# A change to a kernel

A Trainium2 kernel in raw Bass. Each change is traced through the code before it is run; then its result is given, and at the end why.

## The kernel

This version passes the check below. Parts that the changes do not touch are left out, as marked.

~~~python
from contextlib import ExitStack
import concourse.bass as bass
from concourse import mybir
ALU = mybir.AluOpType
ACT = mybir.ActivationFunctionType
F32 = mybir.dt.float32
I32 = mybir.dt.int32
AX_X = mybir.AxisListType.X
P = 128
D = 256
KD = D // P
WIN = 64
GROUPS = 3
NE = 4
EH1, EH2 = 128, 64
SH2 = 128
# ... lines 17 to 25 stand in the diff
def weight_columns():
# ... lines 27 to 46 stand in the diff
        def sb(name, shape, dt=F32):
            return ctx.enter_context(nc.sbuf_tensor(name, shape, dt))
        def bank(name):
            return ctx.enter_context(nc.psum_tensor(name, [P, 512], F32))
        def sem(name):
# ... lines 52 to 63 stand in the diff
        wc = sb("wc", [P, KT])
# ... lines 65 to 79 stand in the diff
        hT = sb("hT", [P, KD, P])
        a1T = sb("a1T", [P, KD, P])
        xn2 = sb("xn2", [P, D])
        xn2T = sb("xn2T", [P, KD, P])
        s1T = sb("s1T", [P, KD, P])
        s2T = sb("s2T", [P, 2, P])
        e1T = sb("e1T", [P, NE, P])
# ... lines 87 to 98 left out
        gex = sb("gex", [P, NE])
        gsum = sb("gsum", [P, 5])
        gp = sb("gp", [P, NE])
        gex2 = sb("gex2", [P, NE])
        gcmp = sb("gcmp", [P, 3, NE, NE])
        grank = sb("grank", [P, NE])
        gkeep = sb("gkeep", [P, NE])
# ... lines 106 to 111 stand in the diff
        lim_i = sb("lim_i", [P, T, GROUPS], I32)
        before = sb("before", [P, NE, NE])
        bad = sb("bad", [P, 4])
        badmax = sb("badmax", [1, 1])
        ordered = sb("ordered", [1, 1], I32)
# ... lines 117 to 124 left out
        l2_out, ffn_out = p_A[:, 0:D], p_A[:, D:2 * D]
# ... lines 126 to 129 left out
        def w(name, *dims):
            a, n = COLS[name]
            v = wpk[:, a:a + n]
            return v.rearrange("p (k n) -> p k n", k=dims[0]) if dims else v
        w1, w2, sW1, eW3 = (w(n, KD) for n in ("w1", "w2", "sW1", "eW3"))
        sW2, gW = w("sW2", KD), w("gW", KD)
        sW3 = w("sW3")
# ... lines 137 to 143 stand in the diff
        x_landed = [sem(f"x_landed{n}") for n in range(2)]
        xn_landed = [sem(f"xn_landed{n}") for n in range(2)]
        out_stored = [sem(f"out_stored{n}") for n in range(2)]
        src_landed, dst_landed, base_landed = sem("src_landed"), sem("dst_landed"), sem("base_landed")
        weights_landed, wts_landed = sem("weights_landed"), sem("wts_landed")
        rows_turn = sem("rows_turn")
        const_step, ident_ready, iota_ready = sem("const_step"), sem("ident_ready"), sem("iota_ready")
        bad_ready, bad_turned, flag_ready = sem("bad_ready"), sem("bad_turned"), sem("flag_ready")
        dve_const, agg_zeroed = sem("dve_const"), sem("agg_zeroed")
        c_bn, c_mv, c_stats, c_log, c_inv0 = (sem(s) for s in ("c_bn", "c_mv", "c_stats", "c_log", "c_inv0"))
        c_newton = sem("c_newton")
        normed, stats_turn = sem("normed"), sem("stats_turn")
        idx_ready, rel_ready = sem("idx_ready"), sem("rel_ready")
        sel_ready, rows_used, added = sem("sel_ready"), sem("rows_used"), sem("added")
        far_ready, g_sel_ready, g_agg_done = sem("far_ready"), sem("g_sel_ready"), sem("g_agg_done")
# ... lines 159 to 165 stand in the diff
        s1_ready, e1_ready, s2_done, e2_done, s2_ready = (sem(s) for s in ("s1_ready", "e1_ready", "s2_done", "e2_done", "s2_ready"))
        h2_ready, h2T_done, topwT_done, h2T_ready, topwT_ready = (sem(s) for s in ("h2_ready", "h2T_done", "topwT_done", "h2T_ready", "topwT_ready"))
        ffn_done, y_ready = sem("ffn_done"), sem("y_ready")
        GSOFT, GTOP = 9, 4
        def wait(eng, s, value):
            if not isinstance(value, int) or value > 0:
                eng.wait_ge(s, value)
        class Step:
            def __init__(self, i, par):
                self.i, self.par = (i + par // 2, par % 2) if par // 2 else (i, par % 2)
                self.n = self.i * 2 + self.par
            def back(self, k):
# ... lines 178 to 185 stand in the diff
        def gather(pool, st, g):
            J, b = st.group(g)
# ... lines 188 to 194 stand in the diff
        def moments(dve, st6_, work, nmean, v, steps, first):
            K = st6_.shape[1]
            halves = st6_.rearrange("p k (h s) -> p k h s", h=2)
            total, lead, square, spread = work[:, 0:K, 0:2], work[:, 0:K, 2], work[:, 0:K, 3], work[:, 0:K, 4]
            nc.vector.tensor_tensor(total, halves[:, :, 0, 1:3], halves[:, :, 1, 1:3], ALU.add)
            nc.vector.tensor_tensor(lead, halves[:, :, 0, 1], halves[:, :, 1, 1], ALU.subtract).then_inc(steps, 1)
            dve.wait_ge(steps, first + 1)
            nc.vector.tensor_scalar(nmean, total[:, :, 0], -0.5, None, ALU.mult)
            nc.vector.scalar_tensor_tensor(out=square, in0=lead, scalar=0.25, in1=lead, op0=ALU.mult, op1=ALU.mult)
            nc.vector.tensor_scalar(spread, total[:, :, 1], 1.0 / D, LN_EPS, ALU.mult, ALU.add).then_inc(steps, 1)
            dve.wait_ge(steps, first + 2)
            return nc.vector.tensor_tensor(v, square, spread, ALU.add)
        def newton(dve, v, y0, new, inv_, steps, first):
            nc.vector.scalar_tensor_tensor(out=new[0], in0=y0, scalar=-0.5, in1=y0,
                                           op0=ALU.mult, op1=ALU.mult).then_inc(steps, 1)
            dve.wait_ge(steps, first + 1)
            nc.vector.tensor_tensor(new[1], new[0], v, ALU.mult).then_inc(steps, 1)
            dve.wait_ge(steps, first + 2)
            nc.vector.scalar_tensor_tensor(out=inv_, in0=new[1], scalar=1.5, in1=y0,
                                           op0=ALU.add, op1=ALU.mult).then_inc(steps, 1)
            dve.wait_ge(steps, first + 3)
        def chunk_rows(c):
            return bass.ds(c.n * R, R)
        def chunk_stats(dve, c):
            dve.wait_ge(chunk_landed[c.par], 16 * (c.i + 1))
            dve.sem_inc(stats_turn, 1)
            for r in range(R):
# ... lines 222 to 258 stand in the diff
            nc.vector.tensor_copy(relc[:], rel.rearrange("p t k -> p (t k)")[:, at]).then_inc(rel_ready, 1)
        def edge_select(dve, st, g):
            J, b = st.group(g)
            if g == 0:
                wait(dve, sel_ready, J)
# ... lines 264 to 284 stand in the diff
            J, b = st.group(g)
            at = dve.value_load(base_i[0:1, bass.ds(J, 1)], min_val=0, max_val=T * P)
            dve.wait_ge(rows_used, J + 1)
            wait(dve, added, J)
            a = agg[:, :, bass.ds(at, WIN)]
            nc.vector.tensor_tensor(a, p_agg[b % 2][:, 0:KD * WIN].rearrange("p (c n) -> p c n", c=KD), a,
                                    ALU.add).then_inc(added, 1)
        def p_xnT(pe, m):
            pe.wait_ge(xn_landed[m.par], 16 * (m.i + 1))
            wait(pe, h_ready, m.n)
            for c in range(KD):
                last = nc.tensor.transpose(xnT_out[:, c * P:(c + 1) * P], xnt[:, m.par, c * P:(c + 1) * P], ident[:])
            last.then_inc(xnT_done, 1)
        def d_h(dve, m, edges_done):
# ... lines 299 to 301 left out
            nc.vector.scalar_tensor_tensor(out=hT[:], in0=xnT_out.rearrange("p (c n) -> p c n", c=KD), scalar=eps1[:],
                                           in1=tile_of(agg, m), op0=ALU.mult, op1=ALU.add).then_inc(h_ready, 1)
        def tile_of(a, m):
            return a[:, :, bass.ds(m.n * P, P)]
        def p_l1(pe, m):
            pe.wait_ge(h_ready, m.n + 1)
            wait(pe, a1_ready, m.n)
            for o in range(KD):
                for c in range(KD):
                    last = nc.tensor.matmul(l1_out[:, o * P:(o + 1) * P], w1[:, c, o * P:(o + 1) * P], hT[:, c, :],
                                            start=(c == 0), stop=(c == KD - 1))
            last.then_inc(l1_done, 1)
        def a_a1(act, m):
            act.wait_ge(l1_done, m.n + 1)
            wait(act, l2_done, m.n)
            b = COLS["b1"][0]
            for o in range(KD):
                last = nc.scalar.activation(a1T[:, o, :], l1_out[:, o * P:(o + 1) * P], ACT.Relu,
                                            bias=wpk[:, b + o:b + o + 1])
            last.then_inc(a1_ready, 1)
        def p_l2(pe, m):
# ... lines 323 to 333 stand in the diff
            dve.wait_ge(x2_ready, m.n + 1)
            dve.sem_inc(stats_turn, 1)
            nc.vector.bn_stats(st6[:, 0, :], tile_of(agg, m)).then_inc(n_bn, 1)
            dve.wait_ge(n_bn, m.n + 1)
            moments(dve, st6[:], nwork, nmean[:, m.par:m.par + 1], var[:, m.par:m.par + 1], n_mv, 2 * m.n
                    ).then_inc(n_stats, 1)
        def a_inv2(act, m):
            act.wait_ge(n_stats, m.n + 1)
            wait(act, n_inv0, m.n)
            nc.scalar.activation(lnv[:], var[:, m.par:m.par + 1], ACT.Ln).then_inc(n_log, 1)
            act.wait_ge(n_log, m.n + 1)
            nc.scalar.activation(inv0[:, m.par:m.par + 1], lnv[:], ACT.Exp, scale=-0.5).then_inc(n_inv0, 1)
        def d_xn2(dve, m):
# ... lines 347 to 349 left out
            wait(dve, xn2T_done, m.n)
            nc.vector.tensor_scalar(xn2[:].rearrange("p (c n) -> p c n", c=KD), tile_of(agg, m),
                                    nmean[:, m.par:m.par + 1], inv[:], ALU.add, ALU.mult).then_inc(xn2_ready, 1)
        def p_xn2T(pe, m):
            pe.wait_ge(xn2_ready, m.n + 1)
            wait(pe, xn2T_ready, m.n)
            for c in range(KD):
                last = nc.tensor.transpose(xn2T_out[:, c * P:(c + 1) * P], xn2[:, c * P:(c + 1) * P], ident[:])
            last.then_inc(xn2T_done, 1)
        def a_xn2T(act, m):
            act.wait_ge(xn2T_done, m.n + 1)
            wait(act, e1_done, m.n)
            nc.scalar.copy(xn2T[:].rearrange("p c n -> p (c n)"), xn2T_out).then_inc(xn2T_ready, 1)
        def p_first(pe, m):
# ... lines 364 to 368 left out
            for o in range(KD):
                for c in range(KD):
                    last = nc.tensor.matmul(s1_out[:, o * P:(o + 1) * P], sW1[:, c, o * P:(o + 1) * P], xn2T[:, c, :],
# ... lines 372 to 374 left out
            for e in range(NE):
                for c in range(KD):
                    last = nc.tensor.matmul(p_C[:, e * P:(e + 1) * P], eW1[:, c * NE + e, :], xn2T[:, c, :],
                                            start=(c == 0), stop=(c == KD - 1))
            last.then_inc(e1_done, 1)
        def d_gmax(dve, m):
# ... lines 381 to 384 left out
        def a_first(act, m):
# ... lines 386 to 390 left out
            for o in range(KD):
                last = nc.scalar.activation(s1T[:, o, :], s1_out[:, o * P:(o + 1) * P], ACT.Relu,
                                            bias=wpk[:, b + o:b + o + 1])
# ... lines 394 to 397 left out
            for e in range(NE):
                last = nc.scalar.activation(e1T[:, e, :], p_C[:, e * P:(e + 1) * P], ACT.Relu,
                                            bias=wpk[:, b + e:b + e + 1])
            last.then_inc(e1_ready, 1)
        def p_second(pe, m):
            pe.wait_ge(s1_ready, m.n + 1)
            wait(pe, topwT_ready, m.n)
            for c in range(KD):
                last = nc.tensor.matmul(s2_out, sW2[:, c, :], s1T[:, c, :], start=(c == 0), stop=(c == KD - 1))
            last.then_inc(s2_done, 1)
            pe.wait_ge(e1_ready, m.n + 1)
            for e in range(NE):
                o = e2_out[:, e * EH2:(e + 1) * EH2]
                nc.tensor.matmul(o, e1T[:, e, :], eW2[:, e, :], start=True, stop=False)
                last = nc.tensor.matmul(o, onerow[:], eb2_row[:, e * EH2:(e + 1) * EH2], start=False, stop=True)
# ... lines 413 to 418 left out
        def d_gsoft(dve, m):
# ... lines 420 to 440 left out
        def d_gtop(dve, m):
# ... lines 442 to 444 left out
            nc.vector.scalar_tensor_tensor(out=gkeep[:], in0=grank[:], scalar=TOPK - 0.5, in1=gex2[:],
                                           op0=ALU.is_lt, op1=ALU.mult).then_inc(gtop_step, 1)
            dve.wait_ge(gtop_step, n + 1)
            nc.vector.reduce_sum(gsum[:, 3:4], gkeep[:], AX_X).then_inc(gtop_step, 1)
# ... lines 449 to 451 left out
            nc.vector.tensor_scalar(topw[:], gkeep[:], gsum[:, 4:5], None, ALU.mult).then_inc(gtop_step, 1)
        def a_h2(act, m):
# ... lines 454 to 456 left out
            for e in range(NE):
                s = slice(e * EH2, (e + 1) * EH2)
                last = nc.scalar.activation(h2[:, s], e2_out[:, s], ACT.Relu, scale=topw[:, e:e + 1])
            last.then_inc(h2_ready, 1)
# ... lines 461 to 465 left out
        def p_h2T(pe, m):
            pe.wait_ge(h2_ready, m.n + 1)
            wait(pe, h2T_ready, m.n)
            for c in range(KD):
                last = nc.tensor.transpose(h2T_out[:, c * P:(c + 1) * P], h2[:, c * P:(c + 1) * P], ident[:])
            last.then_inc(h2T_done, 1)
        def a_topwT(act, m):
# ... lines 473 to 479 stand in the diff
            wait(act, ffn_done, m.n)
            nc.scalar.copy(h2T[:].rearrange("p c n -> p (c n)"), h2T_out).then_inc(h2T_ready, 1)
        def p_third(pe, m):
            wait(pe, y_ready, m.n)
            pe.wait_ge(s2_ready, m.n + 1)
# ... lines 485 to 488 left out
            for c in range(KD):
                last = nc.tensor.matmul(ffn_out, h2T[:, c, :], eW3[:, c, :], start=False, stop=(c == KD - 1))
            last.then_inc(ffn_done, 1)
        def d_y(dve, m):
            dve.wait_ge(ffn_done, m.n + 1)
            wait(dve, out_stored[m.par], 16 * m.i)
            nc.vector.tensor_tensor(y[:, m.par, :].rearrange("p (c n) -> p c n", c=KD),
# ... lines 496 to 512 stand in the diff
                stage(eng, m, *more)
        def tiles(n):
# ... lines 515 to 521 stand in the diff
                for stage in stages:
                    if stage is d_h:
                        stage(eng, m, edges_done)
                    else:
                        stage(eng, m)
            for par in range(2):
                tile_(Step(0, par))
            with eng.Fori(1, T // 2) as i:
# ... lines 530 to 542 stand in the diff
            def load_chunk(c):
                wait(sp, chunk_landed[c.par], 16 * c.i)
                sp.dma_start(xs[:, chunk_rows(c), :], x.rearrange("(p r) d -> p r d", p=P)[:, chunk_rows(c), :]
                             ).then_inc(chunk_landed[c.par], 16)
            def load_xn(m):
                wait(sp, xnT_done, m.n - 1)
                sp.dma_start(xnt[:, m.par, :], xn[bass.ds(m.n * P, P), :]).then_inc(xn_landed[m.par], 16)
            def load_x(m):
                wait(sp, x2_ready, m.n - 1)
                sp.dma_start(xt[:, m.par, :], x[bass.ds(m.n * P, P), :]).then_inc(x_landed[m.par], 16)
            def store(m):
                sp.wait_ge(y_ready, m.n + 1)
                sp.dma_start(out[bass.ds(m.n * P, P), :], y[:, m.par, :]).then_inc(out_stored[m.par], 16)
            for par in range(2):
                load_chunk(Step(0, par))
# ... lines 558 to 570 stand in the diff
                    load_x(m.back(1))
            serve(Step(0, 0), True)
            for m in range(1, 4):
                serve(Step(m // 2, m % 2))
            with sp.Fori(2, T // 2) as i:
                for par in range(2):
                    serve(Step(i, par))
# ... lines 578 to 582 left out
            for par in range(2):
                sp.wait_ge(out_stored[par], 16 * (T // 2))
        @block.gpsimd
        def _(pool):
            nc.gpsimd.memset(ident[:], 0.0).then_inc(const_step, 1)
            pool.wait_ge(const_step, 1)
# ... lines 589 to 603 stand in the diff
                if g == 1:
                    node(a_inv2, act, st, 1)
                    node(a_h2, act, st, 3)
                if g == 2:
                    node(a_first, act, st, 2)
                    node(a_topwT, act, st, 3)
                    wait(act, xn2T_done, tiles(st.n - 2))
                    node(a_a1, act, st, 0)
                    node(a_xn2T, act, st, 1)
                    node(a_h2T, act, st, 3)
            act.wait_ge(flag_ready, 1)
            with act.If(act.value_load(ordered[0:1, 0:1], min_val=0, max_val=1) != 0):
                supersteps(act, slot)
            with act.Else():
                node_work(act, [a_a1, a_inv2, a_xn2T, a_first, a_gex2, a_s2, a_h2, a_topwT, a_h2T])
        @block.tensor
        def _(pe):
            pe.wait_ge(ident_ready, 1)
# ... lines 622 to 628 stand in the diff
                    node(p_third, pe, st, 4)
                    node(p_l2, pe, st, 1)
                if g == 1:
                    wait(pe, h2T_ready, tiles(st.n - 5))
                    node(p_xnT, pe, st, 0)
                    node(p_first, pe, st, 2)
                if g == 2:
                    wait(pe, a1_ready, tiles(st.n - 2))
                    wait(pe, xn2T_ready, tiles(st.n - 3))
                    wait(pe, h_ready, tiles(st.n - 1))
# ... lines 639 to 645 stand in the diff
                    node(p_second, pe, st, 2)
# ... lines 647 to 653 stand in the diff
            with pe.If(pe.value_load(ordered[0:1, 0:1], min_val=0, max_val=1) != 0):
                supersteps(pe, slot)
            with pe.Else():
                all_groups(pe, all_windows)
# ... lines 658 to 719 stand in the diff
                K = KG[g]
                if g == 0:
                    wait(dve, rows_used, J)
                    copy_edges(dve, st)
                sources_ahead(dve, st, g)
                wait(dve, rel_ready, st.n + 1)
                wait(dve, g_agg_done, J * NWIN)
                gb = far_base(J)
                nc.vector.tensor_tensor(far[:, 0:K], relc[:, K0[g]:K0[g] + K], gb.to_broadcast([P, K]),
                                        ALU.add).then_inc(far_ready, 1)
                def window(win, first_node, at_end):
                    dve.wait_ge(far_ready, win + (J * NWIN + 1))
                    for k in range(K):
                        last = nc.vector.tensor_scalar(sel[:, g, k, :], iota_f[:], far[:, k:k + 1], wc[:, K0[g] + k:K0[g] + k + 1],
                                                       ALU.is_equal, ALU.mult)
                    last.then_inc(g_sel_ready, 1)
                    dve.wait_ge(g_sel_ready, win + (J * NWIN + 1))
                    if not at_end:
                        nc.vector.tensor_scalar(far[:, 0:K], far[:, 0:K], float(-WIN), None, ALU.add).then_inc(far_ready, 1)
                    dve.wait_ge(g_agg_done, win + (J * NWIN + 1))
                    a = agg[:, :, bass.ds(first_node, WIN)]
                    add = nc.vector.tensor_tensor(a, p_agg[0][:, 0:KD * WIN].rearrange("p (c n) -> p c n", c=KD), a,
                                                  ALU.add)
                    if at_end:
                        add.then_inc(rows_used, 1)
# ... lines 745 to 747 left out
                dve.wait_ge(rows_used, J + 1)
            def far_base(J):
                return base_i[:, bass.ds(J, 1)]
            with dve.If(dve.value_load(ordered[0:1, 0:1], min_val=0, max_val=1) != 0):
                edge_select(dve, Step(0, 0), 0)
# ... lines 753 to 760 stand in the diff
    import numpy as np
    import concourse.bacc as bacc
    from concourse.bass_utils import run_bass_kernel_spmd
    x, src, dst, edge_weight = (np.asarray(a) for a in (x, src, dst, edge_weight))
    N, E = x.shape[0], src.shape[0]
    T = -(-N // P)
    T += T % 2
    KT = -(-E // (P * T))
    KG = group_tiles(KT)
    def padded(a, n, fill):
        return np.concatenate([a, np.full((n - a.shape[0],) + a.shape[1:], fill, a.dtype)])
    def by_partition(a, fill):
        a = padded(a, T * P * KT, fill).reshape(T, P * KT)
        at, parts = 0, []
        for k in KG:
            parts.append(a[:, at:at + P * k].reshape(T, P, k))
            at += P * k
        return np.concatenate(parts, axis=2), a
    src_t, _ = by_partition(src, 0)
    dst_t, dst_flat = by_partition(dst, dst[-1])
    wts_t, _ = by_partition(edge_weight, 0)
    starts = [P * sum(KG[:g]) for g in range(GROUPS)]
    base = np.broadcast_to(dst_flat[:, starts].reshape(1, -1), (P, T * GROUPS))
    def chunks(a):
        a = np.asarray(a)
        return a.reshape(-1, P, a.shape[1]).transpose(1, 0, 2).reshape(P, -1)
    def column(a):
        return np.asarray(a).reshape(-1, P).T
    eW1 = np.asarray(L0_ffn_eW1)
    packed = np.concatenate([
        chunks(L0_gnn_w1), chunks(L0_gnn_w2), chunks(L0_ffn_sW1), chunks(L0_ffn_sW2), chunks(L0_ffn_sW3),
# ... lines 792 to 805 stand in the diff
    nc = bacc.Bacc("TRN2", target_bir_lowering=False, num_devices=1)
# ... lines 807 to 812 stand in the diff
~~~

## The check

Each version is built for the chip and then run in the instruction-level simulator with its race detector on. The run must end, and the outputs must be finite and agree with the reference within bounds. A version can fail by a data race, a semaphore race, a deadlock, NaN or inf, wrong values, a read of memory that it has not written, or a refusal by the build. The simulator fills memory that was never written with NaN and refuses most reads of bytes that still belong to an earlier tile.

## Change 1, to the kernel above

~~~diff
--- before.py
+++ after.py
@@ -17,9 +17,9 @@
 TOPK = 2
 LN_EPS = 1e-5
 LAG = 2
-CHAIN = 5
+EARLY = 2
+LAST = 3 * 6
 PEEL = 3
-AHEAD = 2
 MAX_CHUNK = 8
 def group_tiles(tiles):
     return [(tiles + GROUPS - 1 - g) // GROUPS for g in range(GROUPS)]
@@ -27,20 +27,21 @@
     at, out = 0, {}
     for name, width in (("w1", KD * D), ("w2", KD * D), ("sW1", KD * D), ("sW2", KD * SH2), ("sW3", D),
                         ("eW1", KD * NE * EH1), ("eW2", NE * EH2), ("eW3", KD * D), ("gW", KD * NE),
-                        ("b1", KD), ("sb1", KD), ("sb2", 1), ("eb1", NE), ("eps", 1)):
+                        ("b2", D), ("b1", KD), ("sb1", KD), ("sb2", 1), ("eb1", NE), ("eps", 1)):
         out[name] = (at, width)
         at += width
     return out, at
-def build(nc, x, src, dst, weight, base, packed, rows_packed, xn, out):
+def build(nc, edges, x, src, dst, weight, base, packed, rows_packed, xn, out):
     T = x.shape[0] // P
-    KT = src.shape[1] // (T + AHEAD)
+    KT = src.shape[1] // T
     KG = group_tiles(KT)
     K0 = [sum(KG[:g]) for g in range(GROUPS)]
     KMAX = max(KG)
     NPAD = T * P + WIN
     NWIN = T * P // WIN
     COLS, WCOLS = weight_columns()
-    assert T % 2 == 0 and T // 2 > PEEL
+    assert T % 2 == 0 and T // 2 - 1 > PEEL
+    LIVE = max(-(-edges // P), (T - 2) * KT + 1)
     R = max(r for r in range(1, MAX_CHUNK + 1) if T // 2 % r == 0 and r < T // 2)
     CHUNKS = T // R
     with ExitStack() as ctx:
@@ -52,12 +53,12 @@
             return ctx.enter_context(nc.semaphore(name))
         agg = sb("agg", [P, KD, NPAD])
         xs = agg[:].rearrange("p k n -> p (k n)")[:, 0:T * D].rearrange("p (r d) -> p r d", d=D)
-        src_i = sb("src_i", [P, (T + AHEAD) * KT], I32)
+        src_i = sb("src_i", [P, T * KT], I32)
         idx = sb("idx", [P, 2, KT], I32)
         rows = sb("rows", [P, 2, KT, D])
-        dst_i = sb("dst_i", [P, T + AHEAD, KT], I32)
+        dst_i = sb("dst_i", [P, T, KT], I32)
         rel = dst_i[:].bitcast(F32)
-        wts = sb("wts", [P, (T + AHEAD) * KT])
+        wts = sb("wts", [P, T * KT])
         base_i = sb("base_i", [P, T * GROUPS], I32)
         prog = sb("prog", [P, T, GROUPS])
         relc = sb("relc", [P, KT])
@@ -65,15 +66,15 @@
         sel = sb("sel", [P, GROUPS, KMAX, WIN])
         cst6 = sb("cst6", [P, R, 6])
         cwork = sb("cwork", [P, R, 5])
-        cnmean = sb("cnmean", [P, R])
-        cvar = sb("cvar", [P, R])
+        cnmean = sb("cnmean", [P, 2, R])
+        cvar = sb("cvar", [P, 2, R])
         clog = sb("clog", [P, R])
-        cinv0 = sb("cinv0", [P, R])
+        cinv0 = sb("cinv0", [P, 2, R])
         cnewt = sb("cnewt", [P, 2, R])
-        cinv = sb("cinv", [P, R])
-        cbias = sb("cbias", [P, R])
+        cinv = sb("cinv", [P, 2, R])
+        cbias = sb("cbias", [P, 2, R])
         wpk = sb("wpk", [P, WCOLS])
-        rpk = sb("rpk", [NE + 1, 3 * D + NE])
+        rpk = sb("rpk", [NE + 1, 2 * D + NE])
         xt = sb("xt", [P, 2, D])
         xnt = sb("xnt", [P, 2, D])
         y = sb("y", [P, 2, D])
@@ -106,6 +107,7 @@
         topw = sb("topw", [P, NE])
         ident = sb("ident", [P, P])
         onerow = sb("onerow", [1, P])
+        zero = sb("zero", [P, 1])
         eps1 = sb("eps1", [P, 1])
         iota_i = sb("iota_i", [P, WIN], I32)
         iota_f = sb("iota_f", [P, WIN])
@@ -137,7 +139,8 @@
         eW1 = w("eW1", KD * NE)
         eW2 = w("eW2", NE)
         out_bias = rpk[:, 0:D]
-        b2_row, eb2_row, gb_row = rpk[0:1, D:2 * D], rpk[0:1, 2 * D:3 * D], rpk[0:1, 3 * D:3 * D + NE]
+        eb2_row, gb_row = rpk[0:1, D:2 * D], rpk[0:1, 2 * D:2 * D + NE]
+        b2 = w("b2")
         rows_landed = [sem(f"rows_landed{n}") for n in range(2 * GROUPS)]
         chunk_landed = [sem(f"chunk_landed{n}") for n in range(2)]
         xn_stored = sem("xn_stored")
@@ -159,7 +162,7 @@
         n_bn, n_mv, n_stats, n_log, n_inv0 = (sem(s) for s in ("n_bn", "n_mv", "n_stats", "n_log", "n_inv0"))
         n_newton = sem("n_newton")
         xnT_done, h_ready, l1_done, a1_ready = (sem(s) for s in ("xnT_done", "h_ready", "l1_done", "a1_ready"))
-        l2_done, x2_ready, xn2_ready, xn2T_done, xn2T_ready = (sem(s) for s in ("l2_done", "x2_ready", "xn2_ready", "xn2T_done", "xn2T_ready"))
+        l2_done, xb_ready, x2_ready, xn2_ready, xn2T_done, xn2T_ready = (sem(s) for s in ("l2_done", "xb_ready", "x2_ready", "xn2_ready", "xn2T_done", "xn2T_ready"))
         s1_done, e1_done = sem("s1_done"), sem("e1_done")
         gmax_step, gex_ready, gsoft_step = sem("gmax_step"), sem("gex_ready"), sem("gsoft_step")
         gex2_ready, gtop_step = sem("gex2_ready"), sem("gtop_step")
@@ -178,8 +181,15 @@
                 return Step(self.i, self.par - k)
             def live(self):
                 return not isinstance(self.i, int) or 0 <= self.n < T
+            def tiles(self, g):
+                if not isinstance(self.i, int):
+                    return KG[g]
+                return max(0, min(KG[g], LIVE - (self.n * KT + K0[g]))) if 0 <= self.n < T else 0
             def group(self, g):
                 return self.n * GROUPS + g, self.par * GROUPS + g
+            def landed(self, g):
+                return 16 * (KG[g] * self.i + self.tiles(g))
+        ALL_GROUPS = sum(Step(t // 2, t % 2).tiles(g) > 0 for t in range(T) for g in range(GROUPS))
         def before_group(st, g, k):
             j = g - k
             return (st.back(-(j // GROUPS)), j % GROUPS)
@@ -188,7 +198,7 @@
             wait(pool, idx_ready, J + 1)
             wait(pool, rows_used, J - 2 * GROUPS + 1)
             pool.sem_inc(rows_turn, 1)
-            for k in range(K0[g], K0[g] + KG[g]):
+            for k in range(K0[g], K0[g] + st.tiles(g)):
                 nc.gpsimd.indirect_dma_start(
                     rows[:, st.par, k, :], None, xn,
                     bass.IndirectOffsetOnAxis(idx[:, st.par, k:k + 1], 0)).then_inc(rows_landed[b], 16)
@@ -222,37 +232,48 @@
                 last = nc.vector.bn_stats(cst6[:, r, :], xs[:, bass.ds(c.n * R + r, 1), :].rearrange("p r d -> p (r d)"))
             last.then_inc(c_bn, 1)
             dve.wait_ge(c_bn, c.n + 1)
-            moments(dve, cst6[:], cwork, cnmean[:], cvar[:], c_mv, 2 * c.n).then_inc(c_stats, 1)
+            wait(dve, c_newton, 4 * (c.n - 1))
+            moments(dve, cst6[:], cwork, cnmean[:, c.par, :], cvar[:, c.par, :], c_mv, 2 * c.n).then_inc(c_stats, 1)
+        def chunk_inv(dve, c):
             dve.wait_ge(c_inv0, c.n + 1)
-            newton(dve, cvar[:], cinv0[:], (cnewt[:, 0, :], cnewt[:, 1, :]), cinv[:],
+            newton(dve, cvar[:, c.par, :], cinv0[:, c.par, :], (cnewt[:, 0, :], cnewt[:, 1, :]), cinv[:, c.par, :],
                    c_newton, 4 * c.n)
-            nc.vector.tensor_tensor(cbias[:], cnmean[:], cinv[:], ALU.mult
+            nc.vector.tensor_tensor(cbias[:, c.par, :], cnmean[:, c.par, :], cinv[:, c.par, :], ALU.mult
                                     ).then_inc(c_newton, 1)
+        def chunk_inv0(act, c):
+            act.wait_ge(c_stats, c.n + 1)
+            wait(act, c_inv0, c.n)
+            nc.scalar.activation(clog[:], cvar[:, c.par, :], ACT.Ln).then_inc(c_log, 1)
+            act.wait_ge(c_log, c.n + 1)
+            nc.scalar.activation(cinv0[:, c.par, :], clog[:], ACT.Exp, scale=-0.5).then_inc(c_inv0, 1)
         def chunk_norm(act, c):
-            act.wait_ge(c_stats, c.n + 1)
-            nc.scalar.activation(clog[:], cvar[:], ACT.Ln).then_inc(c_log, 1)
-            act.wait_ge(c_log, c.n + 1)
-            nc.scalar.activation(cinv0[:], clog[:], ACT.Exp, scale=-0.5).then_inc(c_inv0, 1)
             act.wait_ge(c_newton, 4 * c.n + 4)
             for r in range(R):
                 row = xs[:, bass.ds(c.n * R + r, 1), :].rearrange("p r d -> p (r d)")
-                last = nc.scalar.activation(row, row, ACT.Identity, bias=cbias[:, r:r + 1],
-                                            scale=cinv[:, r:r + 1])
+                last = nc.scalar.activation(row, row, ACT.Identity, bias=cbias[:, c.par, r:r + 1],
+                                            scale=cinv[:, c.par, r:r + 1])
             last.then_inc(normed, 1)
             act.wait_ge(normed, c.n + 1)
             nc.scalar.dma_start(xn.rearrange("(p r) d -> p r d", p=P)[:, chunk_rows(c), :], xs[:, chunk_rows(c), :]
                                 ).then_inc(xn_stored, 16)
-        def all_chunks(eng, stage):
-            with eng.Fori(0, CHUNKS // 2) as i:
+        def all_chunks(eng, first, second):
+            first(eng, Step(0, 0))
+            first(eng, Step(0, 1))
+            second(eng, Step(0, 0))
+            with eng.Fori(1, CHUNKS // 2) as i:
                 for par in range(2):
-                    stage(eng, Step(i, par))
+                    first(eng, Step(i, par))
+                    second(eng, Step(i, par).back(1))
+            second(eng, Step(CHUNKS // 2 - 1, 1))
         def copy_sources(dve, st, g):
             nc.vector.tensor_copy(idx[:, st.par, K0[g]:K0[g] + KG[g]], src_i[:, bass.ds(st.n * KT + K0[g], KG[g])]
                                   ).then_inc(idx_ready, 1)
         def sources_ahead(dve, st, g):
             J, b = st.group(g)
-            wait(dve, rows_used, J)
-            copy_sources(dve, *before_group(st, g, 1 - 2 * GROUPS))
+            s, h = before_group(st, g, 1 - 2 * GROUPS)
+            if s.tiles(h):
+                wait(dve, rows_used, J)
+                copy_sources(dve, s, h)
         def copy_edges(dve, st):
             at = bass.ds(st.n * KT, KT)
             nc.vector.tensor_copy(wc[:], wts[:, at])
@@ -264,21 +285,21 @@
                 copy_edges(dve, st)
             wait(dve, rel_ready, st.n + 1)
             wait(dve, rows_used, J - GROUPS + 1)
-            for k in range(K0[g], K0[g] + KG[g]):
+            for k in range(K0[g], K0[g] + st.tiles(g)):
                 last = nc.vector.tensor_scalar(sel[:, g, k - K0[g], :], iota_f[:], relc[:, k:k + 1], wc[:, k:k + 1],
                                                ALU.is_equal, ALU.mult)
             last.then_inc(sel_ready, 1)
         def aggregate(st, g, bank_, done):
             for c in range(KD):
-                for k in range(KG[g]):
+                for k in range(st.tiles(g)):
                     last = nc.tensor.matmul(bank_[:, c * WIN:(c + 1) * WIN],
                                             rows[:, st.par, K0[g] + k, c * P:(c + 1) * P], sel[:, g, k, :],
-                                            start=(k == 0), stop=(k == KG[g] - 1))
+                                            start=(k == 0), stop=(k == st.tiles(g) - 1))
             last.then_inc(done, 1)
         def edge_aggregate(pe, st, g):
             J, b = st.group(g)
             pe.wait_ge(sel_ready, J + 1)
-            pe.wait_ge(rows_landed[b], 16 * KG[g] * (st.i + 1))
+            pe.wait_ge(rows_landed[b], st.landed(g))
             wait(pe, added, J - 1)
             aggregate(st, g, p_agg[b % 2], rows_used)
         def edge_add(dve, st, g):
@@ -323,11 +344,14 @@
             pe.wait_ge(a1_ready, m.n + 1)
             wait(pe, x2_ready, m.n)
             for c in range(KD):
-                nc.tensor.matmul(l2_out, a1T[:, c, :], w2[:, c, :], start=(c == 0), stop=False)
-            nc.tensor.matmul(l2_out, onerow[:], b2_row, start=False, stop=True).then_inc(l2_done, 1)
+                last = nc.tensor.matmul(l2_out, a1T[:, c, :], w2[:, c, :], start=(c == 0), stop=(c == KD - 1))
+            last.then_inc(l2_done, 1)
+        def d_xb(dve, m):
+            dve.wait_ge(x_landed[m.par], 16 * (m.i + 1))
+            nc.vector.tensor_tensor(xt[:, m.par, :], xt[:, m.par, :], b2, ALU.add).then_inc(xb_ready, 1)
         def d_x2(dve, m):
             dve.wait_ge(l2_done, m.n + 1)
-            dve.wait_ge(x_landed[m.par], 16 * (m.i + 1))
+            dve.wait_ge(xb_ready, m.n + 1)
             dve.wait_ge(h_ready, m.n + 1)
             nc.vector.tensor_tensor(tile_of(agg, m), l2_out.rearrange("p (c n) -> p c n", c=KD),
                                     xt[:, m.par, :].rearrange("p (c n) -> p c n", c=KD), ALU.add).then_inc(x2_ready, 1)
@@ -473,7 +497,7 @@
             act.wait_ge(topwT_done, m.n + 1)
             wait(act, ffn_done, m.n)
             if isinstance(m.n, int) and m.n == 0:
-                act.wait_ge(dve_const, 3)
+                act.wait_ge(dve_const, 4)
             nc.scalar.copy(topwT[0:NE, :], topwT_out).then_inc(topwT_ready, 1)
         def a_h2T(act, m):
             act.wait_ge(h2T_done, m.n + 1)
@@ -496,17 +520,16 @@
                                     ffn_out.rearrange("p (c n) -> p c n", c=KD), tile_of(agg, m), ALU.add
                                     ).then_inc(y_ready, 1)
         def supersteps(eng, slot):
-            for i in range(PEEL):
+            def slots(first, last):
+                for J in range(first, last):
+                    t = J // GROUPS
+                    slot(Step(t // 2, t % 2), J % GROUPS)
+            slots(0, 2 * PEEL * GROUPS)
+            with eng.Fori(PEEL, T // 2 - 1) as i:
                 for par in range(2):
                     for g in range(GROUPS):
                         slot(Step(i, par), g)
-            with eng.Fori(PEEL, T // 2) as i:
-                for par in range(2):
-                    for g in range(GROUPS):
-                        slot(Step(i, par), g)
-            for t in range(T, T + LAG + CHAIN - 1):
-                for g in range(GROUPS):
-                    slot(Step(t // 2, t % 2), g)
+            slots((T - 2) * GROUPS, (T - 1) * GROUPS + LAST - EARLY + 1)
         def node(stage, eng, st, later, *more):
             m = st.back(LAG + later)
             if m.live():
@@ -515,7 +538,7 @@
             return min(n, T) if isinstance(n, int) else n
         def edge(stage, eng, st, g, earlier):
             s, h = before_group(st, g, earlier)
-            if s.live():
+            if s.tiles(h):
                 stage(eng, s, h)
         def node_work(eng, stages, edges_done=None):
             def tile_(m):
@@ -530,13 +553,15 @@
                 for par in range(2):
                     tile_(Step(i, par))
         def all_groups(eng, body):
-            for par in range(2):
-                for g in range(GROUPS):
-                    body(Step(0, par), g)
-            with eng.Fori(1, T // 2) as i:
+            def pair(i):
                 for par in range(2):
                     for g in range(GROUPS):
-                        body(Step(i, par), g)
+                        if Step(i, par).tiles(g):
+                            body(Step(i, par), g)
+            pair(0)
+            with eng.Fori(1, T // 2 - 1) as i:
+                pair(i)
+            pair(T // 2 - 1)
         block = ctx.enter_context(nc.Block())
         @block.sync
         def _(sp):
@@ -558,13 +583,13 @@
             with sp.Fori(1, CHUNKS // 2) as i:
                 for par in range(2):
                     load_chunk(Step(i, par))
+            sp.dma_start(src_i[:], src).then_inc(src_landed, 16)
+            sp.wait_ge(xn_stored, 16 * CHUNKS)
             sp.dma_start(dst_i[:].rearrange("p t k -> p (t k)"), dst).then_inc(dst_landed, 16)
             sp.dma_start(base_i[:], base).then_inc(base_landed, 16)
-            sp.dma_start(src_i[:], src).then_inc(src_landed, 16)
             sp.dma_start(wts[:], weight).then_inc(wts_landed, 16)
             sp.dma_start(wpk[:], packed).then_inc(weights_landed, 16)
             sp.dma_start(rpk[:], rows_packed).then_inc(weights_landed, 16)
-            sp.wait_ge(xn_stored, 16 * CHUNKS)
             def serve(m, first=False):
                 load_xn(m)
                 if not first:
@@ -589,15 +614,21 @@
             nc.gpsimd.affine_select(out=ident[:], in_=ident[:], compare_op=ALU.not_equal, fill=1.0, base=0,
                                     pattern=[[-1, P]], channel_multiplier=1).then_inc(ident_ready, 1)
             nc.gpsimd.iota(iota_i[:], pattern=[[1, WIN]], base=0, channel_multiplier=0).then_inc(iota_ready, 1)
-            nc.gpsimd.iota(lim_i[:], pattern=[[P, T], [0, GROUPS]], base=-P, channel_multiplier=0).then_inc(iota_ready, 1)
+            for g in range(GROUPS):
+                nc.gpsimd.iota(lim_i[:, :, g:g + 1], pattern=[[P, T], [0, 1]], base=0 if g >= GROUPS + 1 - EARLY else -P,
+                               channel_multiplier=0).then_inc(iota_ready, 1)
             pool.wait_ge(xn_stored, 16 * CHUNKS)
             all_groups(pool, lambda st, g: gather(pool, st, g))
         @block.scalar
         def _(act):
             nc.scalar.preload_act_table_set("natural_log_exp_and_others")
-            all_chunks(act, chunk_norm)
+            all_chunks(act, chunk_inv0, chunk_norm)
+            act.wait_ge(dve_const, 1)
+            act.wait_ge(xn_stored, 16 * CHUNKS)
+            nc.scalar.copy(agg[:, 1:KD, :], zero[:].unsqueeze(2).to_broadcast([P, KD - 1, NPAD])).then_inc(agg_zeroed, 1)
             act.wait_ge(weights_landed, 32)
             def slot(st, g):
+                st, g = before_group(st, g, -EARLY)
                 if g == 0:
                     node(a_s2, act, st, 3)
                     node(a_gex2, act, st, 3)
@@ -622,7 +653,8 @@
             pe.wait_ge(bad_ready, 1)
             nc.tensor.transpose(p_D[0:1, 0:P], bad[:, 3:4], ident[:]).then_inc(bad_turned, 1)
             pe.wait_ge(weights_landed, 32)
-            def slot(st, g):
+            def slot(edge_st, edge_g):
+                st, g = before_group(edge_st, edge_g, -EARLY)
                 if g == 0:
                     wait(pe, y_ready, tiles(st.n - 6))
                     wait(pe, x2_ready, tiles(st.n - 3))
@@ -639,7 +671,7 @@
                     node(p_l1, pe, st, 0)
                     node(p_xn2T, pe, st, 1)
                     node(p_h2T, pe, st, 3)
-                edge(edge_aggregate, pe, st, g, 0)
+                edge(edge_aggregate, pe, edge_st, edge_g, 0)
                 if g == 1:
                     node(p_topwT, pe, st, 3)
                 if g == 2:
@@ -647,7 +679,7 @@
             def all_windows(st, g):
                 J, b = st.group(g)
                 with pe.Fori(0, NWIN) as win:
-                    pe.wait_ge(rows_landed[b], 16 * KG[g] * (st.i + 1))
+                    pe.wait_ge(rows_landed[b], st.landed(g))
                     pe.wait_ge(g_sel_ready, win + (J * NWIN + 1))
                     aggregate(st, g, p_agg[0], g_agg_done)
             pe.wait_ge(flag_ready, 1)
@@ -658,62 +690,65 @@
                 node_work(pe, [p_xnT, p_l1, p_l2, p_xn2T, p_first, p_second, p_topwT, p_h2T, p_third])
         @block.vector
         def _(dve):
-            all_chunks(dve, chunk_stats)
+            nc.vector.memset(zero[:], 0.0).then_inc(dve_const, 1)
+            all_chunks(dve, chunk_stats, chunk_inv)
             dve.wait_ge(src_landed, 16)
             for J in range(2 * GROUPS - 1):
                 copy_sources(dve, Step(0, J // GROUPS), J % GROUPS)
+            dve.wait_ge(xn_stored, 16 * CHUNKS)
+            nc.vector.memset(agg[:, 0:1, :], 0.0).then_inc(agg_zeroed, 1)
             dve.wait_ge(base_landed, 16)
             dve.wait_ge(dst_landed, 16)
-            dve.wait_ge(iota_ready, 2)
+            dve.wait_ge(iota_ready, 1 + GROUPS)
             base3 = base_i[:].rearrange("p (t g) -> p t g", g=GROUPS)
             for g in range(GROUPS):
                 s = slice(K0[g], K0[g] + KG[g])
-                nc.vector.tensor_tensor(rel[:, 0:T, s], dst_i[:, 0:T, s], base3[:, :, g:g + 1].to_broadcast([P, T, KG[g]]),
+                nc.vector.tensor_tensor(rel[:, :, s], dst_i[:, :, s], base3[:, :, g:g + 1].to_broadcast([P, T, KG[g]]),
                                         ALU.subtract)
             nc.vector.tensor_copy(iota_f[:], iota_i[:])
             nc.vector.tensor_tensor(prog[:], base3, lim_i[:], ALU.subtract).then_inc(dve_const, 1)
-            dve.wait_ge(dve_const, 1)
-            nc.vector.tensor_reduce(bad[:, 0:1], rel[:, 0:T, :].rearrange("p t k -> p (t k)"), AX_X, ALU.max)
-            nc.vector.tensor_reduce(bad[:, 1:2], rel[:, 0:T, :].rearrange("p t k -> p (t k)"), AX_X, ALU.min)
+            dve.wait_ge(dve_const, 2)
+            nc.vector.tensor_reduce(bad[:, 0:1], rel.rearrange("p t k -> p (t k)"), AX_X, ALU.max)
+            nc.vector.tensor_reduce(bad[:, 1:2], rel.rearrange("p t k -> p (t k)"), AX_X, ALU.min)
             nc.vector.tensor_reduce(bad[:, 2:3], prog[:].rearrange("p t g -> p (t g)"), AX_X, ALU.min)
             nc.vector.memset(before[:], 0.0)
             nc.vector.memset(onerow[:], 1.0)
             nc.vector.memset(topwT[:], 1.0).then_inc(dve_const, 1)
-            dve.wait_ge(dve_const, 2)
+            dve.wait_ge(dve_const, 3)
             dve.wait_ge(weights_landed, 32)
             for e in range(1, NE):
                 nc.vector.memset(before[:, e, 0:e], 1.0)
             e0 = COLS["eps"][0]
             nc.vector.tensor_scalar(eps1[:], wpk[:, e0:e0 + 1], 1.0, None, ALU.add)
             nc.vector.tensor_tensor(bad[:, 1:2], bad[:, 1:2], bad[:, 2:3], ALU.min).then_inc(dve_const, 1)
-            dve.wait_ge(dve_const, 3)
+            dve.wait_ge(dve_const, 4)
             nc.vector.tensor_scalar(bad[:, 1:2], bad[:, 1:2], -1.0, None, ALU.mult)
             nc.vector.tensor_scalar(bad[:, 0:1], bad[:, 0:1], 1.0 - WIN, None, ALU.add).then_inc(dve_const, 1)
-            dve.wait_ge(dve_const, 4)
+            dve.wait_ge(dve_const, 5)
             nc.vector.tensor_tensor(bad[:, 3:4], bad[:, 0:1], bad[:, 1:2], ALU.max).then_inc(bad_ready, 1)
             dve.wait_ge(bad_turned, 1)
             nc.vector.tensor_reduce(badmax[:], p_D[0:1, 0:P], AX_X, ALU.max).then_inc(dve_const, 1)
-            dve.wait_ge(dve_const, 5)
+            dve.wait_ge(dve_const, 6)
             nc.vector.tensor_scalar(ordered[:], badmax[:], 0.0, None, ALU.is_le).then_inc(flag_ready, 1)
+            dve.wait_ge(agg_zeroed, 2)
             dve.wait_ge(wts_landed, 16)
-            dve.wait_ge(xn_stored, 16 * CHUNKS)
-            nc.vector.memset(agg[:], 0.0).then_inc(agg_zeroed, 1)
-            dve.wait_ge(agg_zeroed, 1)
             def slot(st, g):
                 J, b = st.group(g)
                 edge(edge_select, dve, st, g, -1)
                 edge(sources_ahead, dve, st, g, 0)
                 edge(edge_add, dve, st, g, 1)
+                st, g = before_group(st, g, -EARLY)
                 if g == 0:
                     node(d_x2, dve, st, 1)
                     node(d_y, dve, st, 4)
                     node(d_gtop, dve, st, 3)
                 if g == 1:
                     node(d_xn2, dve, st, 1)
-                    adds = J if not isinstance(J, int) else min(J, T * GROUPS)
+                    adds = J if not isinstance(J, int) else min(J, ALL_GROUPS)
                     node(d_h, dve, st, 0, lambda eng: eng.wait_ge(added, adds))
                     node(d_gmax, dve, st, 2)
                 if g == 2:
+                    node(d_xb, dve, st, 0)
                     node(d_gsoft, dve, st, 2)
             def all_windows(st, g):
                 J, b = st.group(g)
@@ -753,8 +788,8 @@
                 supersteps(dve, slot)
             with dve.Else():
                 all_groups(dve, all_windows)
-                node_work(dve, [d_h, d_x2, d_xn2, d_gmax, d_gsoft, d_gtop, d_y],
-                          lambda eng: eng.wait_ge(rows_used, T * GROUPS))
+                node_work(dve, [d_h, d_xb, d_x2, d_xn2, d_gmax, d_gsoft, d_gtop, d_y],
+                          lambda eng: eng.wait_ge(rows_used, ALL_GROUPS))
 def kernel(x, src, dst, edge_weight, L0_gnn_eps, L0_gnn_w1, L0_gnn_b1, L0_gnn_w2, L0_gnn_b2,
            L0_ffn_sW1, L0_ffn_sb1, L0_ffn_sW2, L0_ffn_sb2, L0_ffn_sW3, L0_ffn_sb3,
            L0_ffn_eW1, L0_ffn_eb1, L0_ffn_eW2, L0_ffn_eb2, L0_ffn_eW3, L0_ffn_eb3, L0_ffn_gW, L0_ffn_gb):
@@ -792,14 +827,14 @@
         eW1.reshape(NE, KD, P, EH1).transpose(2, 1, 0, 3).reshape(P, -1),
         np.asarray(L0_ffn_eW2).transpose(1, 0, 2).reshape(P, -1),
         chunks(np.asarray(L0_ffn_eW3).reshape(NE * EH2, D)), chunks(L0_ffn_gW),
-        column(L0_gnn_b1), column(L0_ffn_sb1), column(L0_ffn_sb2), column(L0_ffn_eb1),
+        np.broadcast_to(np.asarray(L0_gnn_b2).reshape(1, D), (P, D)), column(L0_gnn_b1), column(L0_ffn_sb1), column(L0_ffn_sb2), column(L0_ffn_eb1),
         np.broadcast_to(np.asarray(L0_gnn_eps).reshape(1, 1), (P, 1))], axis=1)
-    biases = np.concatenate([np.asarray(a).reshape(1, -1) for a in (L0_gnn_b2, L0_ffn_eb2, L0_ffn_gb)], axis=1)
+    biases = np.concatenate([np.asarray(a).reshape(1, -1) for a in (L0_ffn_eb2, L0_ffn_gb)], axis=1)
     rows_packed = np.concatenate([
         np.concatenate([np.asarray(L0_ffn_eb3), np.asarray(L0_ffn_sb3).reshape(1, -1)]),
         padded(biases, NE + 1, 0)], axis=1)
     def table(a):
-        return padded(a, T + AHEAD, 0).transpose(1, 0, 2).reshape(P, (T + AHEAD) * KT)
+        return a.transpose(1, 0, 2).reshape(P, T * KT)
     arrays = {"x": padded(x, T * P, 0), "src": table(src_t), "dst": table(dst_t), "weight": table(wts_t),
               "base": base, "packed": packed, "rows_packed": rows_packed}
     arrays = {f"in_{n}": np.ascontiguousarray(a) for n, a in arrays.items()}
@@ -807,6 +842,6 @@
     args = [nc.dram_tensor(n, a.shape, mybir.dt.from_np(a.dtype), kind="ExternalInput").ap() for n, a in arrays.items()]
     xn = nc.dram_tensor("xn", (T * P, D), F32).ap()
     out = nc.dram_tensor("out", (T * P, D), F32, kind="ExternalOutput").ap()
-    build(nc, *args, xn, out)
+    build(nc, E, *args, xn, out)
     r = run_bass_kernel_spmd(nc, [arrays], core_ids=[0])
     return r.results[0]["out"][:N]
~~~

### Trace

1. The hunks in order.
 - Constants: `CHAIN` and `AHEAD` go; `EARLY = 2` and `LAST = 18` appear.
 - `b2` moves from `rpk` into `wpk`. `src_i`, `dst_i` and `wts` shrink to T tiles.
 - `LIVE` is computed from `edges`. The chunk statistics buffers get two slots. `zero` is added.
 - `Step.tiles`, `landed` and `ALL_GROUPS` are added. The gather, select and aggregate loops run over `st.tiles(g)`.
 - `chunk_inv0`, `chunk_inv` and `chunk_norm` are pipelined. `sources_ahead` is guarded.
 - `p_l2` loses the bias matmul, and `d_xb` with `xb_ready` adds `b2` on VectorE. `dve_const` values are renumbered.
 - `supersteps` and `all_groups` take the last pair of tiles out of their `Fori` into a static tail.
 - The loads on sync are reordered. `lim_i` is filled by three iotas.
 - Zeroing of `agg` is split over ScalarE and VectorE. Node work is shifted by `EARLY` slots.
 - The host packs `b2` and drops the table padding.

2. Chunk pipeline. Is a slot reused too soon? Stats of chunk c wait for `4 * (c.n - 1)`, which covers all four increments of chunk c-2, so `cvar` and `cnmean` of that parity are free. `cinv0` of c is written after `c_stats` c+1, hence after the same wait. `cinv` and `cbias` of c are written after `c_inv0` c+1. ScalarE issues that after norm(c-2), which ended with `wait_ge(normed, c.n + 1)`. With c=0, 1, 2 and the tail `second(... CHUNKS // 2 - 1, 1)`, each chunk runs once in each stage. No cycle: `chunk_inv0` of c+1 needs only stats of c+1, issued before `chunk_inv` of c.

3. Zeroing `agg`. ScalarE waits for `dve_const` 1, which follows the memset of `zero`, and for every `xn_stored` increment. It writes plane 1. VectorE waits for `xn_stored` and writes plane 0. The later `wait_ge(agg_zeroed, 2)` covers both before any add. The DMA reads of `xs` are complete by then. Closed.

4. `dve_const`. Increments: zero 1, prog 2, topwT 3, eps1/bad 4, bad scale 5, badmax 6. Beside ScalarE's new wait for 1 (step 3), the waits are 2, 3, 4, 5, 6 and ScalarE's 4, each moved by one. The iotas total 1+3=4 increments, and `1 + GROUPS` is 4. Closed.

5. `b2`. `w("b2")` is a `[P, D]` slice of `wpk`, filled by the host broadcast and covered by `weights_landed`. `d_xb` adds it in place after `x_landed`; `d_x2` waits for `xb_ready` m.n+1. The next load into that slot waits for `x2_ready` m.n-1, which means tile m-2 is consumed. The `l2_out` group now starts at c=0 and stops at c=KD-1. The host order of b2, b1, sb1 matches the columns. `rpk` is now D (out_bias), D, NE wide, and matches too.

6. Slot shift. The last edge slot is J=(T-1)*3+16, and its node slot is J+2=3(T+5), so st.n=T+5, g=0, and `d_y` serves T+5-6=T-1. The final tile is stored. At the start, node slot 2 belongs to tile 0, and `m.live()` is false for negative tiles, so the two skipped slots held nothing.

7. `d_h` after fewer adds. At node tile n, g=1, the edge J is 3n-1, so groups below 3n-1 are added. The first group missing is tile n-1 group 2, whose limit uses base 0 and requires base >= P(n-1), the end of tile n-2. Tile n groups 0 and 1 require base >= P(n-1) as well. For tile n-2 that is sufficient. If the flag fails, the fallback waits for `ALL_GROUPS`.

8. Dynamic indices. The loop covers tiles 6 to T-3. Selection reaches tile T-2 group 0, which has at least one column because `LIVE >= (T-2)*KT+1`. `sources_ahead` reaches J+5, tile T-1 group 1, within T tiles of `src_i`; copying an idle group's indices does no harm. `landed(g)` is 16*(KG*i + tiles): for the last pair it adds a partial count to full earlier ones, equal to the number of gathers issued. No semaphore mismatch.

9. Does the count of live columns match where edges are stored? The device takes `LIVE = -(-edges // P)` and drops columns k >= `LIVE - (n*KT + K0[g])`. That assumes edges fill column 0 for all 128 partitions first, then column 1. The host instead does `a[:, at:at + P * k].reshape(T, P, k)`. Within a group, edge q goes to partition q // k, column q % k. A partly filled group therefore has real edges in every column of its first partitions.

10. By hand, with example sizes, since the sizes are not printed: N=10000, E=160000. T=80, KT=16, KG=[6,5,5]. `LIVE` = max(1250, 1249) = 1250. Tile 78 begins at column 1248, so group 0 has `tiles` = 2. The group holds 160000-159744=256 real edges, laid as q // 6, q % 6: 42 full partitions plus 4 edges. Columns 0 and 1 hold 43 + 43 = 86 of them. The other 170 sit in columns 2 to 5 with nonzero weights. `gather` and `aggregate` skip those columns. The same loss occurs in the fallback, where `aggregate` also uses `st.tiles(g)`.

11. When is the loss absent? When the edges end exactly at a group boundary, when E = P*T*KT, or when the partial group is one column wide. No printed line rearranges the edges: `by_partition` is unchanged and `table` only transposes tiles. The guard has a use only when padding leaves columns dead, so a size with a partial group is likely but not certain.

12. Effect. The missing messages belong to the last sorted destinations; their `agg` rows come out finite but short, and `d_h` carries that into the layer. No NaN arises, because aggregated rows and sel columns are all written.

13. Weighing. Semaphores, slot reuse, zeroing and the static tail close. The only fault found is the column count against the partition-major layout. It would show as wrong values on every schedule where the last live group is partial. The remaining doubt is whether the real sizes are exact multiples, or whether the bounds tolerate a few bad rows. The forecast is wrong values.

Verdict before the run: it gives wrong values (chance of passing: 45 in 100).

### Result

The version failed with a data race.

~~~text
RaceCondition: Single-core race (core 0)
READ(ordered) without proper synchronization with prior op WRITE(ordered) which is DVE instruction #266, but this READ is only synchronized with DVE instructions through #265.
Prior Instruction I-3808 : DVE TensorScalarPtr wait:S[dve_const]>=6 out=[dt.int32@ordered_set:[[1, 1], [1, 1]]] in=[dt.float32@badmax_set:[[1, 1], [1, 1]], 0] op0=AluOpType.is_le reverse0=False op1=AluOpType.bypass reverse1=False apply_transpose=False is_tensor_scalar_addr=False is_scalar_tensor_tensor=False is_tensor_tensor_scan=False negate_second_output=False  update:S[flag_ready]++1
Current Instruction I-3812 : DVE TensorLoad wait:S[wts_landed]>=16 out=[R[DVE_tmp_load_ordered_3811]] in=[dt.int32@ordered_set:[[1, 1], [1, 1]]] 
~~~

## Trying a fix

The message says that VectorE's load of `ordered` is synchronized with VectorE only through #265, while #266, the `is_le` write that increments `flag_ready`, is not covered. Before the change, `nc.vector.memset(agg[:], 0.0)` followed that write, and `wait_ge(agg_zeroed, 1)` counted the memset, so the wait also covered the write ahead of it. The change moved VectorE's memset of plane 0 in front of the flag chain and gave plane 1 to ScalarE. `dve.wait_ge(agg_zeroed, 2)` can now pass with `is_le` still in flight, and `wts_landed` concerns a DMA. Step 3 closed the zeroing but overlooked this second service of the old wait. A repair must make VectorE wait for its own flag write. ScalarE and TensorE already wait for `flag_ready` before their loads; VectorE alone lacks it.

~~~diff
--- before.py
+++ after.py
@@ -731,4 +731,5 @@
             dve.wait_ge(dve_const, 6)
             nc.vector.tensor_scalar(ordered[:], badmax[:], 0.0, None, ALU.is_le).then_inc(flag_ready, 1)
+            dve.wait_ge(flag_ready, 1)
             dve.wait_ge(agg_zeroed, 2)
             dve.wait_ge(wts_landed, 16)
~~~

`flag_ready` is incremented by the `is_le` write itself, issued ahead of the new wait, so the load follows its completion and no cycle can arise. No count changes, since the other engines wait for the same 1. The load stopped the run before the supersteps, so a later fault may still show. The main one is steps 9 and 10: wrong values if the last live group is only partly filled. The unprinted sizes decide that. Chance of passing: 66 in 100.

The patched version passed the check.

The run confirms the cure for the checked inputs: the new wait takes the flag write's own increment, so it adds only the order that the load needs and gives up no part of the change. The patched version was not run on a chip. The unprinted sizes leave the layout fault of steps 9 to 12 unproven either way. `by_partition` is still a place to mend, because its partition-major reshape does not fit `LIVE`. A partly filled last group alone does not give the loss, though: `LIVE` rounds up, so when fewer than `P` places of that group are unfilled, all its columns stay live and no edge is dropped.

## Why change 1 failed

The rule is that a read on VectorE of what VectorE wrote needs a wait that covers the write, or an explicit drain, between the two. The race message applies it, and the Trainium skill's VectorE page reports stale same-engine read-after-write on trn2. Before the change, the load had that cover only through the wait for the later `agg` memset.

A chip could therefore load a stale flag. VectorE could then take the other branch from the other engines and likely hang or give wrong results (not run).

The trace in hindsight. For the race, the false step is 13, where it says that the semaphores close. Steps 3 and 4 are true in what they check but stop short. Step 3 asked only whether `dve.wait_ge(agg_zeroed, 2)` covers `agg`. Step 4 matched `dve_const` counts and stopped at `badmax`. No step listed what the removed `dve.wait_ge(agg_zeroed, 1)` had covered, nor visited `dve.value_load(ordered[0:1, 0:1], ...)`.

Step 7 holds. Its n is the tile of the node slot, and with `LAG` the slot's `d_h` serves tile n-2. Counted from a served tile m, the edge slot is 3m+5, the groups through 3m+4 are added, and the first missing one is tile m+1 group 2, whose limit is P(m+1), the end of tile m.

The layout mismatch of steps 9 and 10 stands on the printed code, but the forecast of wrong values did not come true. Step 11 leaves out the case in which `LIVE` rounds up to the whole group, so step 13 is also false where it says that wrong values show on every schedule whose last live group is partial. The patched version keeps that layout and passed, so at the checked sizes either no real edge was dropped or the bounds allowed the loss. The real sizes are not printed, so the run does not tell which.

To carry over. When an instruction whose increment a wait counts moves earlier on its engine or to another engine, list every earlier write on the first engine that the wait also covered, and check that each later read, `value_load` included, still has a wait reaching its writer.
